# A change to a kernel

A Trainium2 kernel in Tile for eight cores. Each change is traced through the code before it is run; then its result is given, and at the end why.

## The inputs

From the reference program:

~~~python
kernel_name = 'mk_seq_preln_d1_jaxref_r8_8e1583'
~~~

The reference program's inputs, by name, type and shape, before any split over the cores:

~~~text
L0_attn_x: bfloat16 [16, 256, 128]
L0_attn_Wq: bfloat16 [128, 128]
L0_attn_bq: bfloat16 [128]
L0_attn_Wk: bfloat16 [128, 128]
L0_attn_bk: bfloat16 [128]
L0_attn_Wv: bfloat16 [128, 128]
L0_attn_bv: bfloat16 [128]
L0_attn_Wo: bfloat16 [128, 128]
L0_attn_bo: bfloat16 [128]
L0_ffn_Wg: bfloat16 [128, 8]
L0_ffn_Ws1: bfloat16 [128, 256]
L0_ffn_Ws3: bfloat16 [128, 256]
L0_ffn_Ws2: bfloat16 [256, 128]
L0_ffn_We1: bfloat16 [8, 128, 256]
L0_ffn_We3: bfloat16 [8, 128, 256]
L0_ffn_We2: bfloat16 [8, 256, 128]
~~~

## The kernel

This version passes the check below.

~~~python
import numpy as np
from concourse import mybir
BF = mybir.dt.bfloat16
HF = mybir.dt.float16
F32 = mybir.dt.float32
ACT = mybir.ActivationFunctionType
OP = mybir.AluOpType
ET = mybir.EngineType
AX = mybir.AxisListType
H, DH, S, D, FF, E = 16, 8, 256, 128, 256, 8
SCALE = 1.0 / float(np.sqrt(DH))
def input_shard_spec():
    return {"L0_attn_x": (("core_a", "core_b", "hbm"), None, None)}
def _constants():
    p = np.arange(128)
    t = np.arange(2)
    pos = np.concatenate([(2 * p[None, :] + t[:, None]).reshape(-1), np.arange(S)]).astype(np.float32)
    inv = (1.0 / 10000.0 ** (np.arange(0, DH, 2, dtype=np.float32) / DH)).astype(np.float32)
    pair = (p % 8) // 2
    freq = np.where(pair % 2 == 0, inv[0], inv[2]).astype(np.float32)
    ang = freq[:, None] * pos[None, :]
    sign = np.where(p % 2 == 0, -1.0, 1.0).astype(np.float32)
    mask = np.zeros((128, 4), np.float32)
    mask[p, (p % 32) // 8] = 1.0
    cs = [np.cos(ang), np.sin(ang) * sign[:, None]]
    return np.concatenate([np.eye(128, dtype=np.float32), mask] + [c[:, S * s:S * s + S] for s in range(2) for c in cs],
                          axis=1).astype(np.float16)
def kernel(tc, ins, outs):
    nc = tc.nc
    V, A, G, T, SP = nc.vector, nc.scalar, nc.gpsimd, nc.tensor, nc.sync
    x = ins["L0_attn_x"]
    out = outs[0]
    cb_d = nc.inline_tensor(_constants(), name="cb_tab")
    with tc.sbuf_pool(name="const", bufs=1) as cp, tc.sbuf_pool(name="work", bufs=2) as wp, \
            tc.psum_pool(name="pM", bufs=2) as pM, tc.psum_pool(name="pA", bufs=1) as pA:
        order_ = tc.manual_schedule(engines={ET.PE, ET.Activation, ET.DVE, ET.Pool, ET.SP})
        order_.__enter__()
        xs = cp.tile([128, 2, 2, 128], BF, name="xs")
        cb = cp.tile([128, 132], HF, name="cb")
        rope = [cp.tile([128, 2, 256], HF, name="rope%d" % s) for s in range(2)]
        W = {n: cp.tile([128, 128], BF, name="W" + n) for n in "qkvo"}
        brow = cp.tile([128, 4, 128], BF, name="brow")
        Wg = cp.tile([128, 8], BF, name="Wg")
        W1 = cp.tile([128, 9, 256], BF, name="W1")
        W3 = cp.tile([128, 9, 256], BF, name="W3")
        W2 = cp.tile([128, 9, 2, 128], BF, name="W2")
        W3s = cp.tile([128, 256], HF, name="W3s")
        def ldx(s):
            SP.dma_start(out=xs[:, s], in_=x[s, :, :].rearrange(("(p t) d -> p t d", "(t p) d -> p t d")[s], t=2))
        def ldw(n):
            SP.dma_start(out=W[n][:], in_=ins["L0_attn_W" + n][:, :])
        ldx(0)
        SP.dma_start(out=cb[:], in_=cb_d[:, 0:132])
        ldw("k")
        ldw("q")
        SP.dma_start(out=rope[0][:].rearrange("p a b -> p (a b)"), in_=cb_d[:, 132:644])
        ldw("v")
        ldx(1)
        ident = cb[:, 0:128]
        warm = cp.tile([128, 128], BF, name="warm")
        tiny = cp.tile([128, 4], F32, name="tiny")
        eps = cp.tile([128, 1], F32, name="eps")
        ones = cp.tile([128, 256], HF, name="ones")
        mhalf = cp.tile([128, 2], F32, name="mhalf")
        va = cp.tile([128, 2, 2, 16, 9], HF, name="va")
        mask = cp.tile([128, 4, 256], HF, name="mask")
        Wsw = {n: cp.tile([128, 128], BF, name="Wsw" + n) for n in "kq"}
        bsw = cp.tile([128, 2, 128], BF, name="bsw")
        G.memset(brow[:, 0:2], 0.0)
        V.memset(brow[:, 2:4], 0.0)
        for i, n in enumerate("kq"):
            G.dma_start(out=brow[0:1, i], in_=ins["L0_attn_b" + n][:].unsqueeze(0))
        SP.dma_start(out=brow[0:1, 2], in_=ins["L0_attn_bv"][:].unsqueeze(0))
        ldw("o")
        SP.dma_start(out=brow[0:1, 3], in_=ins["L0_attn_bo"][:].unsqueeze(0))
        SP.dma_start(out=rope[1][:].rearrange("p a b -> p (a b)"), in_=cb_d[:, 644:1156])
        SP.dma_start(out=Wg[:], in_=ins["L0_ffn_Wg"][:, :])
        SP.dma_start(out=W1[:, 8], in_=ins["L0_ffn_Ws1"][:, :])
        SP.dma_start(out=W3[:, 8], in_=ins["L0_ffn_Ws3"][:, :])
        SP.dma_start(out=W2[:, 8], in_=ins["L0_ffn_Ws2"][:, :].rearrange("(p c) d -> p c d", c=2))
        SP.dma_start(out=W1[:, 0:8], in_=ins["L0_ffn_We1"][:, :, :].rearrange("e d f -> d e f"))
        SP.dma_start(out=W3[:, 0:8], in_=ins["L0_ffn_We3"][:, :, :].rearrange("e d f -> d e f"))
        SP.dma_start(out=W2[:, 0:8], in_=ins["L0_ffn_We2"][:, :, :].rearrange("e (p c) d -> p e c d", c=2))
        V.memset(warm[:], 0.0)
        V.memset(tiny[:], 1.0)
        V.memset(eps[:], 1e-5)
        V.memset(bsw[:], 0.0)
        V.memset(ones[:], 1.0)
        V.memset(mhalf[:], -0.5)
        V.memset(va[:, :, :, :, 8], 1.0)
        A.activation(tiny[:, 2:3], tiny[:, 0:1], ACT.Sqrt)
        def swap_w(n, eng):
            d2 = Wsw[n][:].rearrange("p (a b) -> p a b", b=2)
            s2 = W[n][:].rearrange("p (a b) -> p a b", b=2)
            for b in range(2):
                eng.tensor_copy(d2[:, :, b], s2[:, :, 1 - b])
        bd = bsw[0:1].rearrange("p i (a b) -> p i a b", b=2)
        bs = brow[0:1, 0:2].rearrange("p i (a b) -> p i a b", b=2)
        for b in range(2):
            G.tensor_copy(bd[:, :, :, b], bs[:, :, :, 1 - b])
        swap_w("k", G)
        G.tensor_copy(mask[:], cb[:, 128:132].unsqueeze(2).to_broadcast([128, 4, 256]))
        def pm(name="pm"):
            return pM.tile([128, 512], F32, name="pm")
        warm4 = warm[:].unsqueeze(1).to_broadcast([128, 4, 128])
        gt = [cp.tile([128, 2, 16], F32, name="gt%d" % s) for s in range(2)]
        rp = [cp.tile([128, 2, 8], F32, name="rp%d" % s) for s in range(2)]
        def warmup(n):
            wps = pm()
            for _ in range(n):
                T.matmul(wps[:], warm[:], warm4, start=True, stop=True)
        warmup(6)
        acc = [pA.tile([128, 512], F32, name="acc%d" % s) for s in range(2)]
        xn = [cp.tile([128, 2, 128], HF, name="xn%d" % s) for s in range(2)]
        xnT = [cp.tile([128, 256], HF, name="xnT%d" % s) for s in range(2)]
        rot = {n: [cp.tile([128, 256], HF, name="rot%s%d" % (n, s)) for s in range(2)] for n in "kq"}
        qz = [cp.tile([128, 16, 256], HF, name="qz%d" % s) for s in range(2)]
        V.memset(qz[0][:, 0:4], 0.0)
        st2 = {}
        mv1 = [cp.tile([128, 2, 2], F32, name="mv1%d" % s) for s in range(2)]
        rs1 = [cp.tile([128, 2], F32, name="rs1%d" % s) for s in range(2)]
        def stats1(s):
            mv, rs = mv1[s], rs1[s]
            st = wp.tile([128, 2, 6], F32, name="st1")
            for t in range(2):
                V.bn_stats(st[:, t], xs[:, s, t])
            if s == 1:
                st2["st1"] = st
                return
            for t in range(2):
                V.bn_aggr(mv[:, t], st[:, t])
            if s == 0:
                sd = wp.tile([128, 2], F32, name="sd")
                A.activation(sd[:], mv[:, :, 1], ACT.Sqrt, bias=eps[:])
                A.activation(tiny[:, 3:4], tiny[:, 0:1], ACT.Exp)
                V.reciprocal(rs[:], sd[:])
        def aggr1(t):
            V.bn_aggr(mv1[1][:, t], st2["st1"][:, t])
        def rstd1():
            ve = wp.tile([128, 2], F32, name="ve")
            V.tensor_scalar(ve[:], mv1[1][:, :, 1], 1e-5, None, OP.add)
            G.tensor_tensor(rs1[1][:], ve[:], mhalf[:], OP.pow)
        def norm1(s):
            for t in range(2):
                V.tensor_scalar(xn[s][:, t], xs[:, s, t], mv1[s][:, t, 0:1], rs1[s][:, t:t + 1], OP.subtract, OP.mult)
        def trans(src, dst, eng=None):
            p = pm()
            pb = p[:].bitcast(HF)
            for t in range(2):
                T.transpose(pb[:, t * 128:(t + 1) * 128], src(t), ident)
            if eng is A:
                A.copy(dst[:], pb[:, 0:256])
            else:
                V.tensor_copy(dst[:], pb[:, 0:256])
        def xT(s):
            trans(lambda t: xn[s][:, t], xnT[s])
        pp = {}
        def proj_b(n):
            i = "kq".index(n)
            p = pp[n, 0] = acc[1 - i]
            T.matmul(p[:, 0:256], brow[:, i], ones[:], start=True, stop=False, skip_group_check=True)
        def proj_s(n):
            T.matmul(pp[n, 0][:, 256:512], bsw[:, "kq".index(n)], ones[:], start=False, stop=False,
                     skip_group_check=True)
        def proj_w(n, s):
            if s:
                pp[n, s] = pm()
            p = pp[n, s]
            T.matmul(p[:, 0:256], W[n][:], xnT[s][:], start=bool(s), stop=True, skip_group_check=True)
            T.matmul(p[:, 256:512], Wsw[n][:], xnT[s][:], start=False, stop=True, skip_group_check=True)
        bcol = cp.tile([128, 4], F32, name="bcol")
        bvc = cp.tile([128, 1], BF, name="bvc")
        bo2 = cp.tile([128, 128], HF, name="bo2")
        G.memset(bo2[:], 0.0)
        def bias_cols():
            p = pm()
            rows = [brow[:, 0], bsw[:, 0], brow[:, 1], bsw[:, 1], brow[:, 2]]
            for j, r in enumerate(rows):
                T.matmul(p[:, j:j + 1], r, ones[:, 0:1], start=(j == 0), stop=True, skip_group_check=True)
            V.tensor_copy(bcol[:], p[:, 0:4])
            V.tensor_copy(bvc[:], p[:, 4:5])
        def bias_out():
            p = pm()
            T.matmul(p[0:1, 0:128], bvc[:], W["o"][:], start=True, stop=False, skip_group_check=True)
            T.matmul(p[0:1, 0:128], ones[:, 0:1], brow[:, 3], start=False, stop=True, skip_group_check=True)
            V.tensor_copy(bo2[0:1], p[0:1, 0:128])
        rr = {}
        kc = cp.tile([128, 512], HF, name="kc")
        qc = cp.tile([128, 256], HF, name="qc")
        rr["q", 0] = cp.tile([128, 2, 256], HF, name="rq")
        def ropem(n, s, a, b):
            if (n, s) not in rr:
                rr[n, s] = wp.tile([128, 2, 256], HF, name="r")
            r = rr[n, s]
            if s:
                for h in range(2):
                    V.scalar_tensor_tensor(r[:, h, a:b], pp[n, s][:, 256 * h + a:256 * h + b],
                                           bcol[:, 2 * "kq".index(n) + h:2 * "kq".index(n) + h + 1],
                                           rope[s][:, h, a:b], OP.add, OP.mult)
                return
            pv_ = kc[:].rearrange("p (h c) -> p h c", h=2)
            V.tensor_tensor(r[:, :, a:b], pv_[:, :, a:b], rope[s][:, :, a:b], OP.mult)
        def ropea(n, s, a, b):
            r = rr[n, s]
            V.tensor_tensor(rot[n][s][:, a:b], r[:, 0, a:b], r[:, 1, a:b], OP.add)
        def qgroup(s, g, a=0, n=4, eng=None):
            r = slice(32 * g, 32 * g + 32)
            (eng or V).tensor_tensor(qz[s][r, 4 * g + a:4 * g + a + n],
                                     rot["q"][s][r].unsqueeze(1).to_broadcast([32, n, 256]), mask[r, a:a + n], OP.mult)
        def vproj(s, eng=None):
            p = pm()
            for t in range(2):
                o = p[:, t * 128:(t + 1) * 128]
                T.matmul(o, xnT[s][:, t * 128:(t + 1) * 128], W["v"][:], start=(t == 0), stop=True,
                         skip_group_check=True)
            (A.copy if eng is A else V.tensor_copy)(
                va[:, s, :, :, 0:8], p[:, 0:256].rearrange("p (t h e) -> p t h e", t=2, h=16))
        oT = [cp.tile([128, 256], HF, name="oT%d" % s) for s in range(2)]
        xn2T = [cp.tile([128, 256], HF, name="xn2T%d" % s) for s in range(2)]
        xw = [cp.tile([128, 8, 256], BF, name="xw%d" % s) for s in range(2)]
        o_ = [cp.tile([128, 2, 16, 8], HF, name="o%d" % s) for s in range(2)]
        xn2 = [cp.tile([128, 2, 128], HF, name="xn2%d" % s) for s in range(2)]
        w = [cp.tile([128, 2, 8], HF, name="w%d" % s) for s in range(2)]
        wT = [cp.tile([16, 128], HF, name="wT%d" % s) for s in range(2)]
        wd = [nc.dram_tensor("wd%d" % s, [16, 128], HF) for s in range(2)]
        wB = [cp.tile([128, 2, 8, 128], HF, name="wB%d" % s) for s in range(2)]
        outsb = cp.tile([128, 2, 2, 128], BF, name="outsb")
        ob0 = cp.tile([128, 258], BF, name="ob0")
        V.memset(ob0[:, 256:258], 1.0)
        every = [cp.tile([128, 8, n], BF, name="every%d" % i) for i, n in enumerate((258, 256))]
        pv = [acc[s][:, 0:288].rearrange("p (t h e) -> p t h e", t=2, h=16) for s in range(2)]
        rcs = [cp.tile([128, 2, 16], F32, name="rc%d" % s) for s in range(2)]
        okc = cp.tile([128, 2, 32], HF, name="okc")
        flag = cp.tile([1, 1], mybir.dt.int32, name="flag")
        def m_rec(s, src=None):
            V.reciprocal(rcs[s][:], (pv[s] if src is None else src)[:, :, :, 8])
        def m_check(s):
            rc = rcs[s][:].rearrange("p t h -> p (t h)")
            lo = wp.tile([128, 32], F32, name="lo")
            G.tensor_scalar(lo[:], rc, 1e18, None, OP.is_le)
            hi = wp.tile([128, 32], F32, name="hi")
            G.tensor_scalar(hi[:], rc, 1e-30, None, OP.is_ge)
            G.tensor_tensor(okc[:, s], lo[:], hi[:], OP.mult)
        okm = cp.tile([128, 1], HF, name="okm")
        def m_ok():
            V.tensor_reduce(okm[:], okc[:].rearrange("p s c -> p (s c)"), AX.X, OP.min)
        def m_ok2():
            p = pm()
            T.matmul(p[:, 0:1], ones[:, 0:128], okm[:], start=True, stop=True)
            V.tensor_scalar(ob0[:, 256:257], p[:, 0:1], 127.5, None, OP.is_ge)
        def m_flag():
            mn = wp.tile([1, 1], F32, name="mn")
            V.tensor_reduce(mn[:], every[0][0:1, :, 256], AX.X, OP.min)
            V.tensor_scalar(flag[:], mn[:], 0.5, None, OP.is_lt)
        def m_norm(s, src=None):
            rc = rcs[s]
            V.tensor_tensor(o_[s][:], (pv[s] if src is None else src)[:, :, :, 0:8], rc[:].unsqueeze(3).to_broadcast([128, 2, 16, 8]),
                            OP.mult)
        def m_oT(s, eng=None):
            trans(lambda t: o_[s][:, t].rearrange("p h e -> p (h e)"), oT[s], eng)
        y_ = {}
        def m_res():
            if "all" not in y_:
                y_["all"] = pA.tile([128, 2, 2, 128], F32, name="acc0")
            for s in range(2):
                y_[s] = y_["all"][:, s]
                for t in range(2):
                    T.matmul(y_[s][:, t], ident, xs[:, s, t], start=(s + t == 0), stop=False, skip_group_check=True)
                    T.matmul(y_[s][:, t], ones[:, 0:128], bo2[:], start=False, stop=False, skip_group_check=True)
        def m_wo(s):
            for t in range(2):
                T.matmul(y_[s][:, t], oT[s][:, t * 128:(t + 1) * 128], W["o"][:], start=False, stop=True,
                         skip_group_check=True)
        def m_stats(s, pool=True):
            p = y_[s].rearrange("p t d -> p (t d)")
            mv = wp.tile([128, 2, 2], F32, name="mv2")
            st = wp.tile([128, 2, 6], F32, name="st2")
            for t in range(2):
                V.bn_stats(st[:, t], p[:, t * 128:(t + 1) * 128])
            for t in range(2):
                V.bn_aggr(mv[:, t], st[:, t])
            ve = wp.tile([128, 2], F32, name="ve")
            (G if s and pool else V).tensor_scalar(ve[:], mv[:, :, 1], 1e-5, None, OP.add)
            rs = wp.tile([128, 2], F32, name="rs2")
            if pool:
                G.tensor_tensor(rs[:], ve[:], mhalf[:], OP.pow)
            else:
                sd = wp.tile([128, 2], F32, name="sd2")
                A.activation(sd[:], ve[:], ACT.Sqrt)
                V.reciprocal(rs[:], sd[:])
            st2["mv", s] = (mv, rs)
        def m_xn2(s):
            p = y_[s].rearrange("p t d -> p (t d)")
            mv, rs = st2["mv", s]
            if s == 1:
                nm = wp.tile([128, 2], F32, name="nm")
                V.scalar_tensor_tensor(nm[:], mv[:, :, 0], -1.0, rs[:], OP.mult, OP.mult)
                for t in range(2):
                    A.activation(xn2[s][:, t], p[:, t * 128:(t + 1) * 128], ACT.Identity, bias=nm[:, t:t + 1],
                                 scale=rs[:, t:t + 1])
                return
            for t in range(2):
                V.tensor_scalar(xn2[s][:, t], p[:, t * 128:(t + 1) * 128], mv[:, t, 0:1], rs[:, t:t + 1],
                                OP.subtract, OP.mult)
        def m_x2T(s, eng=None):
            trans(lambda t: xn2[s][:, t], xn2T[s], eng)
        nz = cp.tile([128, 8], BF, name="nz")
        G.memset(nz[:], 1e-20 / 128)
        def m_gate(s):
            pg = pm()
            for t in range(2):
                o = pg[:, t * 8:(t + 1) * 8]
                T.matmul(o, xn2T[s][:, t * 128:(t + 1) * 128], Wg[:], start=(t == 0), stop=(s == 0),
                         skip_group_check=True)
                if s == 1:
                    T.matmul(o, ones[:, 0:128], nz[:], start=False, stop=True, skip_group_check=True)
            st2["g", s] = pg
        def m_top2(s):
            m_top2a(s)
            m_top2b(s)
            m_top2c(s)
        def m_top2a(s):
            pg = st2["g", s]
            g8 = gt[s][:, :, 0:8]
            if s == 0:
                eg = wp.tile([128, 16], F32, name="eg")
                A.activation(eg[:], pg[:, 0:16], ACT.Exp, scale=-1.0)
                e1 = wp.tile([128, 16], F32, name="e1")
                V.tensor_scalar(e1[:], eg[:], 1.0, None, OP.add)
                V.reciprocal(g8, e1[:].rearrange("p (t e) -> p t e", t=2))
            else:
                sg = wp.tile([128, 16], F32, name="sg")
                A.activation(sg[:], pg[:, 0:16], ACT.Silu)
                rx = wp.tile([128, 16], F32, name="rx")
                V.reciprocal(rx[:], pg[:, 0:16])
                st2["x", s] = (sg, rx)
        def m_top2b(s):
            g8 = gt[s][:, :, 0:8]
            if s == 1:
                sg, rx = st2["x", s]
                V.tensor_tensor(g8, sg[:].rearrange("p (t e) -> p t e", t=2),
                                rx[:].rearrange("p (t e) -> p t e", t=2), OP.mult)
            m8 = wp.tile([128, 2, 8], F32, name="m8")
            for t in range(2):
                V.max(m8[:, t], gt[s][:, t, 0:8])
            st2["m", s] = m8
        def m_top2c(s):
            g8 = gt[s][:, :, 0:8]
            m8 = st2["m", s]
            V.tensor_copy(rp[s][:, :, 0:2], m8[:, :, 0:2])
            den = wp.tile([128, 2], F32, name="den")
            V.tensor_tensor(den[:], m8[:, :, 0], m8[:, :, 1], OP.add)
            rd = wp.tile([128, 2], F32, name="rd")
            V.reciprocal(rd[:], den[:])
            rep = wp.tile([128, 2, 16], F32, name="rep")
            for t in range(2):
                V.match_replace(rep[:, t], rp[s][:, t], gt[s][:, t], 0.0)
            df = wp.tile([128, 2, 8], F32, name="df")
            V.tensor_tensor(df[:], g8, rep[:, :, 0:8], OP.subtract)
            V.scalar_tensor_tensor(w[s][:], df[:], 1.0 / 3.0, rd[:].unsqueeze(2).to_broadcast([128, 2, 8]),
                                   OP.mult, OP.mult)
        def m_wT(s):
            p = pm()
            pb = p[:].bitcast(HF)
            T.transpose(pb[0:16, 0:128], w[s][:].rearrange("p t e -> p (t e)"), ident)
            V.tensor_copy(wT[s][:], pb[0:16, 0:128])
            SP.dma_start(out=wd[s][:, :], in_=wT[s][:])
            for t in (0, 1) if s == 0 else (1,):
                SP.dma_start(out=wB[s][:, t, 4:8].rearrange("p e n -> p (e n)"),
                             in_=wd[s][8 * t + 4:8 * t + 8, :].flatten().unsqueeze(0).to_broadcast([128, 512]))
        def x_pool(s, e0, e1, eng, ts=(0, 1)):
            for t in ts:
                eng.tensor_tensor(xw[s][:, e0:e1, t * 128:(t + 1) * 128], wB[s][:, t, e0:e1],
                                  xn2T[s][:, t * 128:(t + 1) * 128].unsqueeze(1).to_broadcast([128, e1 - e0, 128]),
                                  OP.mult)
        def m_xw(s, ep):
            pw = (pM if ep == 0 else pA).tile([128, 2, 256], F32, name="pm" if ep == 0 else "acc1")
            for ei in range(2):
                for t in range(2):
                    e = 2 * ep + ei
                    T.matmul(pw[:, ei, t * 128:(t + 1) * 128], w[s][:, t, e:e + 1].to_broadcast([128, 128]),
                             ident, start=True, stop=True, skip_group_check=True)
            V.tensor_tensor(xw[s][:, 2 * ep:2 * ep + 2], pw[:],
                            xn2T[s][:].unsqueeze(1).to_broadcast([128, 2, 256]), OP.mult)
        def m_xq(s, t, e0):
            pw = (pM if e0 == 0 else pA).tile([128, 4, 128], F32, name="pm" if e0 == 0 else "acc1")
            for ei in range(4):
                T.matmul(pw[:, ei], w[s][:, t, e0 + ei:e0 + ei + 1].to_broadcast([128, 128]), ident,
                         start=True, stop=True, skip_group_check=True)
            n = slice(t * 128, (t + 1) * 128)
            V.tensor_tensor(xw[s][:, e0:e0 + 4, n], pw[:], xn2T[s][:, n].unsqueeze(1).to_broadcast([128, 4, 128]),
                            OP.mult)
        stats1(0)
        norm1(0)
        proj_b("k")
        proj_b("q")
        warmup(1)
        xT(0)
        swap_w("q", V)
        G.memset(qz[0][:, 4:8], 0.0)
        stats1(1)
        G.memset(qz[0][:, 8:12], 0.0)
        proj_s("k")
        qsw = pm()
        T.matmul(qsw[:, 0:256], bsw[:, 1], ones[:], start=True, stop=False, skip_group_check=True)
        T.matmul(pp["q", 0][:, 0:256], W["q"][:], xnT[0][:], start=False, stop=True, skip_group_check=True)
        T.matmul(qsw[:, 0:256], Wsw["q"][:], xnT[0][:], start=False, stop=True, skip_group_check=True)
        proj_w("k", 0)
        A.copy(qc[:], qsw[:, 0:256])
        for a in (0, 128):
            A.copy(kc[:].rearrange("p (h c) -> p h c", h=2)[:, :, a:a + 128],
                   pp["k", 0][:].rearrange("p (h c) -> p h c", h=2)[:, :, a:a + 128])
        V.tensor_tensor(rr["q", 0][:, 0], pp["q", 0][:, 0:256], rope[0][:, 0], OP.mult)
        aggr1(0)
        V.tensor_tensor(rr["q", 0][:, 1], qc[:], rope[0][:, 1], OP.mult)
        ropea("q", 0, 0, 256)
        ropem("k", 0, 0, 128)
        ropea("k", 0, 0, 128)
        qgroup(0, 0, 0, 2)
        aggr1(1)
        rstd1()
        G.memset(qz[0][:, 12:16], 0.0)
        for g in range(4):
            G.memset(qz[1][:, 4 * g:4 * g + 4], 0.0)
        for s in range(2):
            for i in range(8):
                G.memset(gt[s][:, :, 8 + i:9 + i], -1.0 - i)
                if i < 6:
                    G.memset(rp[s][:, :, 2 + i:3 + i], -1.0 - i)
        G.tensor_scalar(W3s[:], W3[:, 8], 1.0 / 3.0, 0.0, OP.mult, OP.add)
        qgroup(0, 0, 2, 2)
        ropem("k", 0, 128, 256)
        ropea("k", 0, 128, 256)
        qgroup(0, 1)
        norm1(1)
        qgroup(0, 2)
        vproj(0, A)
        warmup(5)
        units = [(s, kt, list(range(4 * g, 4 * g + 4))) for s in range(2) for g in range(4) for kt in range(2)]
        with tc.psum_pool(name="pS", bufs=1) as pS:
            ps_ = {}
            wide = (5, 6, 13, 15)
            pe_ = {}
            def score(i, a):
                s, kt, hs = units[i]
                b = (2 * i + a) % 4
                if i not in wide:
                    ps_[i, a] = pS.tile([128, 2, 256], F32, name="ps%d" % b, offset=2048 * b)[:]
                elif a == 0:
                    pair = pS.tile([128, 2, 2, 256], F32, name="pw%d" % b, offset=2048 * b)
                    ps_[i, 0], ps_[i, 1], ps_[i, 2] = pair[:, 0], pair[:, 1], pair[:]
                h = hs[2 * a]
                T.matmul(ps_[i, a], rot["k"][s][:, kt * 128:(kt + 1) * 128], qz[s][:, h:h + 2], start=True, stop=True)
            def expo(i, a):
                if a == 0:
                    pe_[i] = wp.tile([128, 4, 256], BF, name="pe", bufs=3)
                if i not in wide:
                    A.activation(pe_[i][:, 2 * a:2 * a + 2], ps_[i, a], ACT.Exp, scale=SCALE)
                elif a == 1:
                    A.activation(pe_[i][:].rearrange("p (b h) q -> p b h q", h=2), ps_[i, 2], ACT.Exp, scale=SCALE)
            def pvmm(i):
                s, kt, hs = units[i]
                for a, h in enumerate(hs):
                    for qt in range(2):
                        T.matmul(pv[s][:, qt, h], pe_[i][:, a, qt * 128:(qt + 1) * 128],
                                 va[:, s, kt, h], start=(i % 8 == 0 and a + qt == 0),
                                 stop=(kt == 1), skip_group_check=True)
            between_exp = {14: [lambda: m_top2a(0)]}
            between_score = {7: [lambda: pvmm(7)], 13: [lambda: m_gate(0)]}
            after_score = {
                8: [lambda: m_oT(0)],
                9: [lambda: m_wo(0), lambda: m_stats(0)],
                12: [lambda: m_x2T(0)],
            }
            extra = {
                0: [lambda: xT(1), bias_cols, lambda: qgroup(0, 3)],
                1: [lambda: proj_w("k", 1), lambda: ropem("k", 1, 0, 256), lambda: ropea("k", 1, 0, 256)],
                2: [lambda: proj_w("q", 1), lambda: ropem("q", 1, 0, 256), lambda: ropea("q", 1, 0, 256)],
                3: [lambda: vproj(1), lambda: qgroup(1, 0), lambda: qgroup(1, 2, eng=G)],
                4: [bias_out, lambda: qgroup(1, 1)],
                7: [lambda: m_rec(0), lambda: m_norm(0)],
                8: [m_res, lambda: qgroup(1, 3)],
                9: [lambda: m_check(0)],
                10: [lambda: m_xn2(0)],
                14: [lambda: m_top2b(0), lambda: m_top2c(0), lambda: warmup(2)],
            }
            def run(fs):
                for f in fs or ():
                    f()
            for a in range(2):
                score(0, a)
            for a in range(2):
                score(1, a)
            for i in range(16):
                expo(i, 0)
                run(between_exp.get(i))
                expo(i, 1)
                if i + 2 < 16:
                    score(i + 2, 0)
                run(between_score.get(i))
                if i + 2 < 16:
                    score(i + 2, 1)
                run(after_score.get(i))
                if i != 7:
                    pvmm(i)
                run(extra.get(i))
        A.activation(tiny[:, 2:3], tiny[:, 0:1], ACT.Silu)
        order = [(0, 0, 256, (e,)) for e in (8, 0, 1, 2, 3, 4, 5, 6, 7)]
        order += [(1, 0, 256, (8,))]
        for t in range(2):
            order += [(1, t * 128, 128, es) for es in ((0, 1), (2, 3), (4, 5), (6, 7))]
        NU = len(order)
        h1_, h3_, h_, hs_ = {}, {}, {}, {}
        with tc.psum_pool(name="pH", bufs=2) as pH:
            def fill(i, Wt, src, p):
                s, n0, nt, es = order[i]
                v = p[:, 0:len(es) * 2 * nt].rearrange("p (e c n) -> p e c n", e=len(es), c=2)
                for ei, e in enumerate(es):
                    for c in range(2):
                        wt = W3s[:] if e == 8 and Wt is W3 else Wt[:, e]
                        T.matmul(v[:, ei, c], wt.rearrange("p (m c) -> p c m", c=2)[:, c],
                                 src(s, e)[:, n0:n0 + nt], start=True, stop=True, skip_group_check=True)
            def fill1(i):
                if i not in h1_:
                    h1_[i] = pH.tile([128, 512], F32, name="h1")
                fill(i, W1, lambda s, e: xn2T[s], h1_[i])
            def fill3(i):
                if i not in h3_:
                    h3_[i] = pm() if i in (16, 17) else pH.tile([128, 512], F32, name="h3")
                fill(i, W3, lambda s, e: xn2T[s] if e == 8 else xw[s][:, e], h3_[i])
            sl_ = {}
            def silu(i):
                s, n0, nt, es = order[i]
                n = len(es) * 2 * nt
                sl_[i] = []
                parts = 2 if i == NU - 1 else 1
                for j in range(parts):
                    c = slice(j * n // parts, (j + 1) * n // parts)
                    sl = wp.tile([128, 512], BF, name="sl", bufs=6)
                    A.activation(sl[:, c], h1_[i][:, c], ACT.Silu)
                    sl_[i].append((c, sl))
            def act(i, copy=True):
                s, n0, nt, es = order[i]
                n = len(es) * 2 * nt
                if i not in sl_:
                    silu(i)
                if i not in hs_:
                    hs_[i] = wp.tile([128, 512], BF, name="h", bufs=5)
                h = hs_[i]
                src = h3_[i]
                if copy and i in (1, 5, 6, 8, 9, 10, 11, 12, 13, 14):
                    src = wp.tile([128, 512], BF, name="h3c", bufs=3)
                    A.copy(src[:, 0:n], h3_[i][:, 0:n])
                for c, sl in sl_[i]:
                    V.tensor_tensor(h[:, c], src[:, c], sl[:, c], OP.mult)
                h_[i] = h[:, 0:n].rearrange("p (e c n) -> p e c n", e=len(es), c=2)
            def ymm(i):
                s, n0, nt, es = order[i]
                for t in range(nt // 128):
                    tt = n0 // 128 + t
                    for ei, e in enumerate(es):
                        for c in range(2):
                            T.matmul(y_[s][:, tt], h_[i][:, ei, c, t * 128:(t + 1) * 128], W2[:, e, c],
                                     start=False, stop=(e == 7 and c == 1), skip_group_check=True)
            late = []
            def send(k):
                s, t0, nt = ((0, 0, 2), (1, 0, 1), (1, 1, 1))[k]
                ob = ob0[:] if k == 0 else outsb[:, 1, t0]
                last = A.copy(ob[:, 0:128 * nt].rearrange("p (t d) -> p t d", t=nt), y_[s][:, t0:t0 + nt])
                dst = every[0][:] if k == 0 else every[1][64 * t0:64 * t0 + 64]
                pat = "R p f -> S p R f" if k == 0 else "R (q u) f -> S q R (u f)"
                with tc.collective(replica_groups=[list(range(8))], shared_outs=[dst], sems=1) as cc:
                    (recv,) = cc.sems
                    inc = cc.remote_dma_broadcast_einops(dst, ob, remote_sem=recv, repeat=pat, sizes=None if k == 0 else {"u": 2})
                    cc.wait_inc(recv, inc, acquire=[dst])
                o = out[:, :, :].rearrange("(r s) (p t) d -> s p r (t d)", s=2, t=2)[s]
                if k:
                    o = o[64 * t0:64 * t0 + 64]
                late.append((o, dst[:, :, 0:256]))
                if k != 1:
                    for o, src in late:
                        st = SP.dma_start(out=o, in_=src)
                        if k == 2:
                            tc.add_manual_dep(
                                st.ins, last.ins.name,
                                mybir.DependencyInfo(mybir.DependencyClass.Sync, mybir.DependencyReason.DATA),
                                reason="stores follow the last broadcast")
                    late.clear()
            hb = {
                0: [lambda: m_stats(1)],
                1: [lambda: m_xw(0, 1), lambda: m_xn2(1), lambda: m_x2T(1, A), lambda: m_gate(1)],
                4: [lambda: m_top2a(1), lambda: m_top2b(1)],
                5: [lambda: m_top2c(1), m_ok],
                6: [m_ok2],
                8: [lambda: m_xq(1, 0, 0)],
                9: [lambda: send(0), lambda: m_xq(1, 0, 4)],
                10: [lambda: m_xq(1, 1, 0)],
                11: [lambda: m_xq(1, 1, 4)],
                14: [lambda: send(1)],
            }
            fill1(0)
            silu(0)
            m_rec(1)
            m_norm(1)
            m_wT(0)
            m_xw(0, 0)
            fill3(0)
            m_oT(1, A)
            fill1(1)
            fill3(1)
            m_wo(1)
            order_.__exit__(None, None, None)
            order_ = tc.manual_schedule(engines={ET.Pool, ET.SP, ET.DVE})
            order_.__enter__()
            def pool_early():
                m_check(1)
                x_pool(0, 4, 6, G)
                x_pool(0, 6, 8, G)
            hb[1].append(pool_early)
            def safe_attention():
                for s in range(2):
                    acc_ = pm()
                    pvx = acc_[:, 0:288].rearrange("p (t h e) -> p t h e", t=2, h=16)
                    for h in range(16):
                        for qt in range(2):
                            p = pm()
                            T.matmul(p[:, 0:256], qz[s][:, h, qt * 128:(qt + 1) * 128], rot["k"][s][:],
                                     start=True, stop=True, skip_group_check=True)
                            mx = wp.tile([128, 1], F32, name="mx")
                            V.tensor_reduce(mx[:], p[:, 0:256], AX.X, OP.max)
                            nx = wp.tile([128, 1], F32, name="nx")
                            V.tensor_scalar(nx[:], mx[:], -SCALE, None, OP.mult)
                            pr = wp.tile([128, 256], HF, name="pr")
                            A.activation(pr[:], p[:, 0:256], ACT.Exp, scale=SCALE, bias=nx[:])
                            pb = p[:, 256:512].bitcast(HF)
                            for kt in range(2):
                                T.transpose(pb[:, kt * 128:(kt + 1) * 128], pr[:, kt * 128:(kt + 1) * 128], ident)
                            pt = wp.tile([128, 256], HF, name="pt")
                            V.tensor_copy(pt[:], pb[:, 0:256])
                            for kt in range(2):
                                T.matmul(pvx[:, qt, h], pt[:, kt * 128:(kt + 1) * 128], va[:, s, kt, h],
                                         start=(h + qt + kt == 0), stop=(kt == 1), skip_group_check=True)
                    m_rec(s, pvx)
                    m_norm(s, pvx)
                    m_oT(s)
            def redo():
                warmup(60)
                safe_attention()
                m_res()
                for s in range(2):
                    m_wo(s)
                for s in range(2):
                    m_stats(s, pool=False)
                    m_xn2(s)
                    m_x2T(s)
                    m_gate(s)
                    m_top2(s)
                    for ep in range(4):
                        m_xw(s, ep)
                for d in (h1_, h3_, hs_, sl_):
                    d.clear()
                for i in range(NU):
                    fill1(i)
                    fill3(i)
                    act(i, copy=False)
                    ymm(i)
                again = cp.tile([128, 8, 512], BF, name="again")
                V.tensor_copy(outsb[:], y_["all"][:])
                with tc.collective(replica_groups=[list(range(8))], shared_outs=[again[:]], sems=1) as cc:
                    (recv,) = cc.sems
                    inc = cc.remote_dma_broadcast_einops(
                        again[:], outsb[:].rearrange("p s t d -> p (s t d)"), remote_sem=recv,
                        repeat="R p f -> S p R f")
                    cc.wait_inc(recv, inc, acquire=[again[:]])
                o = out[:, :, :].rearrange("(r s) (p t) d -> s p r (t d)", s=2, t=2)[0]
                SP.dma_start(out=o, in_=again[:, :, 0:256])
                for t in range(2):
                    o = out[:, :, :].rearrange("(r s) (t p) d -> s t p r d", s=2, t=2)[1, t]
                    SP.dma_start(out=o, in_=again[:, :, 256 + 128 * t:384 + 128 * t])
            for i in range(NU):
                act(i)
                if i > 0 and i != NU - 3:
                    ymm(i - 1)
                if i + 2 < NU:
                    fill1(i + 2)
                if i == NU - 3:
                    ymm(i - 1)
                for f in hb.get(i, ()):
                    f()
                if i + 2 < NU:
                    fill3(i + 2)
            ymm(NU - 1)
            send(2)
            m_flag()
            rv = nc.values_load(flag[:], min_val=0, max_val=1)
            with tc.If(rv > 0):
                redo()
        order_.__exit__(None, None, None)
~~~

## The check

Each version is built for the chip and then run in the instruction-level simulator with its race detector on. The run must end, and the outputs must be finite and agree with the reference within bounds. A version can fail by a data race, a semaphore race, a deadlock, NaN or inf, wrong values, a read of memory that it has not written, or a refusal by the build. The simulator fills memory that was never written with NaN and refuses most reads of bytes that still belong to an earlier tile. Tile gives a tile its slot at its first write; tiles of one tag take their slots in the order in which the code first writes them, while other ready work may be reordered; a deadlock over slots is found when the kernel is built.

## Change 1, to the kernel above

~~~diff
--- before.py
+++ after.py
@@ -413,12 +413,12 @@
         V.tensor_tensor(rr["q", 0][:, 0], pp["q", 0][:, 0:256], rope[0][:, 0], OP.mult)
         aggr1(0)
         V.tensor_tensor(rr["q", 0][:, 1], qc[:], rope[0][:, 1], OP.mult)
+        aggr1(1)
         ropea("q", 0, 0, 256)
         ropem("k", 0, 0, 128)
+        rstd1()
         ropea("k", 0, 0, 128)
         qgroup(0, 0, 0, 2)
-        aggr1(1)
-        rstd1()
         G.memset(qz[0][:, 12:16], 0.0)
         for g in range(4):
             G.memset(qz[1][:, 4 * g:4 * g + 4], 0.0)
@@ -439,7 +439,7 @@
         units = [(s, kt, list(range(4 * g, 4 * g + 4))) for s in range(2) for g in range(4) for kt in range(2)]
         with tc.psum_pool(name="pS", bufs=1) as pS:
             ps_ = {}
-            wide = (5, 6, 13, 15)
+            wide = (3, 5, 6, 13, 14, 15)
             pe_ = {}
             def score(i, a):
                 s, kt, hs = units[i]
@@ -465,7 +465,7 @@
                         T.matmul(pv[s][:, qt, h], pe_[i][:, a, qt * 128:(qt + 1) * 128],
                                  va[:, s, kt, h], start=(i % 8 == 0 and a + qt == 0),
                                  stop=(kt == 1), skip_group_check=True)
-            between_exp = {14: [lambda: m_top2a(0)]}
+            before_exp = {15: [lambda: m_top2a(0)]}
             between_score = {7: [lambda: pvmm(7)], 13: [lambda: m_gate(0)]}
             after_score = {
                 8: [lambda: m_oT(0)],
@@ -492,8 +492,8 @@
             for a in range(2):
                 score(1, a)
             for i in range(16):
+                run(before_exp.get(i))
                 expo(i, 0)
-                run(between_exp.get(i))
                 expo(i, 1)
                 if i + 2 < 16:
                     score(i + 2, 0)
~~~

### Trace

1. The hunks in order.
   - Hunk 1 moves `aggr1(1)` to before `ropea("q", 0, 0, 256)`, and `rstd1()` to before `ropea("k", 0, 0, 128)`. It touches `mv1[1]`, `ve` and `rs1[1]`.
   - Hunk 2 sets `wide = (3, 5, 6, 13, 14, 15)`, so units 3 and 14 use the tiles named `pw2` and `pw0`.
   - Hunk 3 replaces `between_exp = {14: ...}` by `before_exp = {15: [lambda: m_top2a(0)]}`.
   - Hunk 4 runs `before_exp.get(i)` ahead of `expo(i, 0)` and drops the `between_exp` run.

2. Hunk 1: are the inputs of the moved calls present? `aggr1(1)` reads `st2["st1"][:, 1]`, written by both `bn_stats` in `stats1(1)`, which comes well before. `rstd1()` reads `mv1[1][:, :, 1]` for both t; `aggr1(0)` and `aggr1(1)` both precede it. Its `G.tensor_tensor(..., OP.pow)` uses `mhalf`, set by a Vector memset near the top, and only SBUF operands, so Pool may run it. On Pool it still stands between `G.memset(qz[0][:, 8:12], 0.0)` and `G.memset(qz[0][:, 12:16], 0.0)`. `norm1(1)` remains later. Closed.

3. Hunk 2, unit 3: could the pair overwrite scores not yet read? b = 6 % 4 = 2, so the pair takes offsets 4096 to 8191, the banks of `ps2` and `ps3`. `score(3, 0)` is written in trip 1 after `expo(1, 0)` and `expo(1, 1)`, the last readers of unit 1. `expo(3, 0)` then only makes `pe_[3]`, and `expo(3, 1)` reads `ps_[i, 2]`, filled by both scores in trip 1. Unit 5 takes `pw2` again in trip 3, after `expo(3, 1)`. Each half is one matmul of 512 fp32, one 2 KiB bank, which is the limit the Trainium skill's PSUM page states. Closed.

4. Unit 14: b = 28 % 4 = 0, offsets 0 to 4095. Its scores come in trip 12 after `expo(12, 0)` and `expo(12, 1)`, the last readers of `ps0` and `ps1` for unit 12. Unit 13 holds banks 2 and 3, and unit 15 takes them in trip 13 after `expo(13, 1)`. The allocation stays within four banks. No cycle of slots appears: every release precedes the next claim in the written order.

5. Hunks 3 and 4: does everything that consumes `m_top2a(0)` still follow it? `m_top2a(0)` for s == 0 ends in `V.reciprocal(g8, e1[:]...)`, with `g8 = gt[s][:, :, 0:8]`. The unchanged table has `14: [lambda: m_top2b(0), lambda: m_top2c(0), lambda: warmup(2)]` in `extra`. Trip 14 now runs: `before_exp.get(14)` gives nothing, `expo(14, 0)`, `expo(14, 1)`, no score since 16 < 16 is false, `pvmm(14)`, then `extra[14]`. Trip 15 then starts with `m_top2a(0)`. So `m_top2b(0)` and `m_top2c(0)` are written before the producer.

6. What do they read? `m_top2b(0)` skips the s == 1 branch and does `V.max(m8[:, t], gt[s][:, t, 0:8])`. The other writers of `gt[0]` are `G.memset(gt[s][:, :, 8 + i:9 + i], -1.0 - i)` with i from 0 to 7, covering columns 8 to 15 only. No statement writes columns 0 to 7 earlier, and `gt` is a `bufs=1` tile of the const pool.

7. Could the scheduler put the reciprocal first? `tc.manual_schedule` lists Activation and DVE, so Vector keeps the written order. Dependencies also follow the program: the later write is a write after a read, and it is held behind the maximum. The maximum therefore reads unwritten bytes on every schedule. `m_top2c(0)` would pass them on through `match_replace`, `df` and `w[0]`.

8. Is something else met sooner? `pg` in `pM` with two slots: `m_gate(0)` takes one and `warmup(2)` takes the other, the one `m_x2T(0)` released after its copy. `m_top2a(0)` reads `pg` in trip 15, before `m_wT(0)` and `m_xw(0, 0)` claim slots after the loop. No hang there. `st2["g", 0]` exists since trip 13, so no Python lookup fails; `m_top2b(0)` needs no key for s == 0.

9. Weighing: the hoist and the wide units close. The certain fault is the read of `gt[0][:, :, 0:8]` by `V.max` one trip before its only producer. The memory holds the NaN fill, so NaN would be the visible form; the first event is the read of bytes never written. The forecast is a failure by an unwritten read.

Verdict before the run: it reads memory that it has not written, or goes out of bounds (chance of passing: 3 in 100).

### Result

The version read memory that it had not written, or went out of bounds.

~~~text
concourse.bass_interp.WorkerFailure: Worker process crashed during simulation: 1 (exit code 1), 2 (exit code 1), 3 (exit code 1), 4 (exit code 1), 5 (exit code 1), 6 (exit code 1), 7 (exit code 1), 8 (exit code 1)
Worker 1 raised RuntimeError: Attempt to read data for sbuf tensor gt0_167 (id: 30) accessed memory that's uninitialized
(The other workers' errors are in this exception's `raised`, and on stderr.)
~~~

## Trying a fix

Steps 5 and 6 found it: the message's `gt0_167` is `gt[0]`, whose columns 0 to 7 `m_top2b(0)` reads in trip 14, before `m_top2a(0)` fills them. The deferral is the change's aim, so the consumers must follow it into trip 15.

~~~diff
--- before.py
+++ after.py
@@ -483,5 +483,6 @@
                 9: [lambda: m_check(0)],
                 10: [lambda: m_xn2(0)],
-                14: [lambda: m_top2b(0), lambda: m_top2c(0), lambda: warmup(2)],
+                14: [lambda: warmup(2)],
+                15: [lambda: m_top2b(0), lambda: m_top2c(0)],
             }
             def run(fs):
~~~

The reciprocal in trip 15 now precedes `V.max` and `match_replace`, and `w[0]` is still written before `m_wT(0)` and `m_xw(0, 0)`. `warmup(2)` stays, so the two `pM` slots are claimed as before, and the gate's slot is released in trip 15. The remaining risk is a fault hidden in the new wide units or the earlier `rstd1()`; their order of reads and writes closes, so a pass is likely. Chance of passing: 94 in 100.

The patched version passed the check.

The patch cures the fault: the run passed with `m_top2a(0)` still deferred to the head of trip 15 and its consumers after it. It gives up the place of `m_top2b(0)` and `m_top2c(0)` in trip 14, which the deferral requires, and adds no other order. The hoist and the wide units 3 and 14 passed along with it, but no run tested either alone. The patched version was not run on a chip.

## Why change 1 failed

A later stage of a split calculation may be issued only after the stage that produces its input. Vector is under `tc.manual_schedule`, so the written order of the calls in the trip tables is the order on the engine.

In the original kernel, `between_exp` ran `m_top2a(0)` between the two `expo` calls of trip 14, ahead of `extra[14]`, and that alone kept the stages in order.

A chip would be harmed too (not run): the code would make the gate's top two, and so `w[0]`, from whatever the SBUF held before.

The trace in hindsight. The trace's forecast was right, for the right cause. Steps 5 and 6 decided it.

Step 8 says that `warmup(2)` takes "the one `m_x2T(0)` released after its copy". `m_x2T(0)` is written in trip 12, `m_gate(0)` in trip 13 and `warmup(2)` in trip 14, with no other `pm()` between, and the gate's tile still holds the other of the two `pM` slots, so this part recounts correctly. Step 2 is wrong in one detail: it says that both `bn_stats` write `st2["st1"][:, 1]`, but only the one of t = 1 does. Since that one also comes well before `aggr1(1)`, the conclusion of the step stands.

The result bears out steps 5 to 7. The patched version keeps hunks 1 and 2 as they were, which supports steps 2 to 4 in the simulator only. Steps 3 and 4 rested on the printed offsets, not on a guess.

To carry over. When a change moves the first stage of a split calculation to another trip of a table-driven loop, list the trips in which the later stages run and check that the producer of each buffer is still issued before them.
